# A change to a kernel

A Trainium2 kernel in raw Bass. Each change is traced through the code before it is run; then its result is given, and at the end why.

## The inputs

The reference program's inputs, by name, type and shape:

~~~text
L0_attn_inp: float32 [1, 1024, 256]
L0_attn_rms_w: float32 [256]
L0_attn_w_qkv: float32 [256, 6144]
L0_attn_k_pos: float32 [32, 64, 64]
L0_attn_v_pos: float32 [32, 64, 64]
L0_attn_kc_w: float32 [32, 64, 64, 64]
L0_attn_kc_b: float32 [32, 64]
L0_attn_vc_w: float32 [32, 64, 64, 64]
L0_attn_vc_b: float32 [32, 64]
L0_attn_mem_kv: float32 [2, 32, 4, 64]
L0_attn_w_comb: float32 [256, 96]
L0_attn_b_comb: float32 [96]
L0_attn_w_out: float32 [2048, 256]
L0_ffn_w1: float32 [1024, 256]
L0_ffn_b1: float32 [1024]
L0_ffn_w2: float32 [256, 1024]
L0_ffn_b2: float32 [256]
~~~

## The kernel

This version passes the check below. Parts that the changes do not touch are left out, as marked.

~~~python
from contextlib import ExitStack
import concourse.bass as bass
from concourse import mybir
F32 = mybir.dt.float32
F32R = mybir.dt.float32r
ALU = mybir.AluOpType
ACT = mybir.ActivationFunctionType
AX = mybir.AxisListType
P = 128
S, DIM, H, DH = 1024, 256, 32, 64
W = 128
CBS = 64
NB = S // CBS
T = S // P
KT = DIM // P
NP = H // 2
DFF = 1024
FT = DFF // P
SCALE = DH ** -0.5
NEG = -1e30
LN_EPS, RMS_EPS, Q_EPS = 1e-5, 1.1920929e-07, 1e-8
WARM = 18
ROUND = 1.5 * 2 ** 23
PRO_ITEMS = ([f"xr{j}" for j in range(4)] + ["k0", "k1", "v0", "v1", "q0", "q1", "g0", "g1"]
             + [f"xn{j}" for j in range(4)] + ["t0", "t1"])
FFN_ITEMS = [f"h{g}_{f}" for g in range(2) for f in range(FT)]
FFN_OUT = [f"f{g}_{j}" for g in range(2) for j in range(2)]
ORDER = PRO_ITEMS + [x for g in range(2) for x in FFN_ITEMS[g * FT:(g + 1) * FT] + FFN_OUT[g * 2:g * 2 + 2]]
RING0 = len(ORDER)
PAIR_ITEMS = ["k0", "k1", "v0", "v1", "q0", "q1", "c0", "c1", "t0", "t1", "y0", "y1", "y2", "y3"]
LAST_ITEMS = ["c0", "c1", "y0", "y1", "y2", "y3"]
RING_PER_PAIR = len(PAIR_ITEMS)
assert RING0 % 2 == 0 and all(int(x[-1]) % 2 == n % 2 for n, x in enumerate(ORDER))
def layer(nc, inp, rms_w, proj_d, pos_d, conv_d, bias_d, w_comb, b_comb, w_out, w1_d, b1, w2_d, b2, out):
    with ExitStack() as ctx:
        def sb(name, shape, dtype=F32, at=ctx):
            return at.enter_context(nc.sbuf_tensor(name, shape, dtype))
        def sem(name):
            return ctx.enter_context(nc.semaphore(name))
        acc = sb("acc", [P, T, DIM])
        xr_h = sb("xr_h", [P, KT, S], F32R)
        xr_l = sb("xr_l", [P, KT, S], F32R)
        pw_h = sb("pw_h", [P, KT, 3, P], F32R)
        pw_l = sb("pw_l", [P, KT, 3, P], F32R)
        pos_T = sb("pos_T", [P, NP, 2, CBS])
        with ExitStack() as early:
            raw = sb("raw", [P, 8192], at=early)
        with ExitStack() as early:
            g_h = sb("g_h", [P, FT, 512], F32R, at=early)
            g_l = sb("g_l", [P, FT, 512], F32R, at=early)
        conv_w = [sb(f"conv_w{s}", [P, CBS, 2 * DH]) for s in (1, 0)][::-1]
        proj_w = [sb(f"proj_w{s}", [P, KT, 3, P]) for s in range(2)]
        out_w = [sb(f"out_w{s}", [P, DIM]) for s in range(2)]
        conv_b = [sb(f"conv_b{s}", [P, DH]) for s in range(2)]
        with ExitStack() as early:
            xn_h = sb("xn_h", [P, KT, S], F32R, at=early)
            xn_l = sb("xn_l", [P, KT, S], F32R, at=early)
        kqv1 = sb("kqv1", [P, 3, S])
        prob = sb("prob", [P, 4, 2, 2 * W])
        k_T = [sb("k_T0", [P, S]), kqv1[:, 0]]
        q_T = [sb("q_T0", [P, S]), kqv1[:, 1]]
        v_T = sb("v_T", [P, S])
        v_tok = [sb("v_tok0", [P, T, P]), kqv1[:, 2].rearrange("p (t n) -> p t n", t=T)]
        kvb = sb("kvb", [P, CBS, 64])
        s_neg = sb("s_neg", [P, 2, 2, 2 * W])
        with ExitStack() as early:
            xr_xn = sb("xr_xn", [P, T, DIM], at=early)
            xr_T = sb("xr_T", [P, KT, S], at=early)
        with ExitStack() as early:
            w1_T = sb("w1_T", [P, KT, DFF], F32R, at=early)
            w2_T = sb("w2_T", [P, FT, DIM], F32R, at=early)
        turned_o = sb("turned_o", [P, 2, 2, 4 * P])
        prob_T = turned_o[:, 0].rearrange("p a (c n) -> p a c n", c=4)
        o_T = turned_o[:, 1]
        ncol = sb("ncol", [P, T, 2])
        lsum = sb("lsum", [P, T, 2])
        rinv = sb("rinv", [P, T, 2])
        rloc = sb("rloc", [P, T, 2])
        gate_p = sb("gate_p", [P, 2, T, 2])
        gate = sb("gate", [P, NP, 2, T, 2])
        c_s = sb("c_s", [P, T, 2, NB])
        c_e = sb("c_e", [P, T, 2, NB])
        c_f = sb("c_f", [P, T, 2 * NB])
        c_p = sb("c_p", [P, T, 3, 2 * NB], F32R)
        c_m = sb("c_m", [P, T * 2])
        c_l = sb("c_l", [P, T * 2])
        c_r = sb("c_r", [P, T * 2])
        c_g = sb("c_g", [P, T * 2])
        pc_T = sb("pc_T", [P, S], F32R)
        conv_s = sb("conv_s", [P, DH])
        cs_T = sb("cs_T", [P, 2 * P])
        ck_bd = sb("ck_bd", [P, 2 * NB])
        cv_f = sb("cv_f", [P, P])
        cv_bd = sb("cv_bd", [P, P], F32R)
        ident = sb("ident", [P, P])
        sel = sb("sel", [P, 64])
        sel_v = sb("sel_v", [P, 3, 32])
        ones = sb("ones", [P, P])
        mask_l = sb("mask_l", [P, 2, W])
        mask_c = sb("mask_c", [P, T, NB])
        block_m = sb("block_m", [P, 2, DH])
        rms_c = sb("rms_c", [P, KT])
        b1_c = sb("b1_c", [P, FT])
        b2_r = sb("b2_r", [P, DIM])
        bc_r = sb("bc_r", [P, 3 * H])
        wcomb = sb("wcomb", [P, KT, 3 * H])
        stat = sb("stat", [P, 8, T])
        wstat = sb("wstat", [P, 12])
        unused = sb("unused", [P, 2])
        sig = sb("sig", [P, T, 3 * H])
        xr = xc = xr_xn
        w1_s = raw[:, 0:2048].rearrange("p (k f) -> p k f", k=KT)
        w2_s = raw[:, 2048:4096].rearrange("p (f e) -> p f e", f=FT)
        w_abs = s_neg[:].rearrange("p a b c -> p (a b c)")
        g_f = [t[:, 512 * m:512 * m + 512] for t in (w_abs, v_T) for m in range(2)]
        bn = sb("bn", [P, T, 6])
        mv = sb("mv", [P, T, 2])
        bank = [ctx.enter_context(nc.psum_tensor(f"bank{n}", [P, 512], F32)) for n in range(8)]
        ring, p_conv, p_sim, p_pt, p_o = bank[0:2], bank[2], bank[3:5], [bank[5], bank[7]], bank[6]
        ck_ps = p_conv[:, 128:160]
        cv_ps = p_conv[0:96, 192:256]
        cst_ps = p_conv[:, 256:512]
        csim_ps = p_conv[:, 256:512].rearrange("p (j g h n) -> p g j h n", j=2, g=4, h=2)
        x_in = [sem(f"x_in{g}") for g in range(4)]
        rms_in, small_in, w12_in, pos_in = sem("rms_in"), sem("small_in"), sem("w12_in"), sem("pos_in")
        proj_in = [sem(f"proj_in{s}") for s in range(2)]
        conv_in = [sem(f"conv_in{s}") for s in range(2)]
        bias_in = [sem(f"bias_in{s}") for s in range(2)]
        outw_in = [sem(f"outw_in{s}") for s in range(2)]
        consts = sem("consts")
        xr_ready, xn_ready = sem("xr_ready"), sem("xn_ready")
        rt_in, rt_out = sem("rt_in"), sem("rt_out")
        dch = sem("dch")
        pch = sem("pch")
        wabs, wsum, wtot, wq_ready, wt_ready = sem("wabs"), sem("wsum"), sem("wtot"), sem("wq_ready"), sem("wt_ready")
        wscale, b2_added = sem("wscale"), sem("b2_added")
        glog, gexp, gates = sem("glog"), sem("gexp"), sem("gates")
        filled = [sem(f"ring_filled{n}") for n in range(2)]
        emptied = [sem(f"ring_emptied{n}") for n in range(2)]
        bd2_ready, bd_ready, conv_done, conv_evac = sem("bd2_ready"), sem("bd_ready"), sem("conv_done"), sem("conv_evac")
        csT_done, csT_evac = sem("csT_done"), sem("csT_evac")
        sel_done, ckcv, csim_done = sem("sel_done"), sem("ckcv"), sem("csim_done")
        csim_read, cs_ready, ce_ready, pc_ready = sem("csim_read"), sem("cs_ready"), sem("ce_ready"), sem("pc_ready")
        w_split = sem("w_split")
        xr_T_ready, x_split = sem("xr_T_ready"), [sem(f"x_split{n}") for n in range(2)]
        xn_h_ready, gh_ready, g_split = sem("xn_h_ready"), sem("gh_ready"), sem("g_split")
        cchain, lchain = sem("cchain"), sem("lchain")
        sim_done, sim_read, exp_done = sem("sim_done"), sem("sim_read"), sem("exp_done")
        r_ready, p_ready, pt_done, pt_evac = sem("r_ready"), sem("p_ready"), sem("pt_done"), sem("pt_evac")
        pv_done, o_evac = sem("pv_done"), sem("o_evac")
        step_begun, split_begun = sem("step_begun"), sem("split_begun")
        stored = sem("stored")
        FREE_EXP, FREE_PT, FREE_PV, FREE_BANK = 4, 4, 2, 1
        def wait_filled(eng, k):
            eng.wait_ge(filled[k % 2], k // 2 + 1)
        def pro(name):
            return ORDER.index(name)
        class Pair:
            def __init__(self, i, s):
                self.i, self.s, self.p = i, s, i * 2 + s
                self.nxt = None if s == -1 else (1 - s)
                self.nxt_use = i + s
            def ordinal(self, name, items=PAIR_ITEMS):
                return self.p * (RING_PER_PAIR // 2) + (RING0 // 2 + items.index(name) // 2 + 1)
        def ring_wait_free(pe, b, ordinal):
            pe.wait_ge(emptied[b], ordinal - 1)
        block = ctx.enter_context(nc.Block())
        @block.sync
        def _(sp):
            def load_proj(q, s):
                sp.dma_start(proj_w[s][:], proj_d[bass.ds(q, 1)].rearrange("a c k j n -> (a c) k j n")).then_inc(proj_in[s], 16)
            def load_conv(q, s):
                src = conv_d[bass.ds(q, 1)].rearrange("a c t n -> (a c) t n")
                for m in range(4):
                    sp.dma_start(conv_w[s][:, 16 * m:16 * m + 16], src[:, 16 * m:16 * m + 16]).then_inc(conv_in[s], 16)
            def load_bias(q, s):
                sp.dma_start(conv_b[s][0:64], bias_d[bass.ds(q, 1)].rearrange("a r n -> (a r) n")).then_inc(bias_in[s], 16)
            def load_outw(q, s):
                sp.dma_start(out_w[s][:], w_out[bass.ds(q * P, P)]).then_inc(outw_in[s], 16)
            for g in range(4):
                sp.dma_start(acc[:, 2 * g:2 * g + 2], inp[0, 256 * g:256 * g + 256].rearrange("(b p) c -> p b c", p=P)).then_inc(x_in[g], 16)
            sp.dma_start(rms_c[:], rms_w.rearrange("(k p) -> p k", p=P), allow_slow_non_contiguous=True).then_inc(rms_in, 16)
            load_proj(0, 0)
            sp.dma_start(pos_T[:], pos_d).then_inc(pos_in, 16)
            sp.dma_start(w1_s, w1_d).then_inc(w12_in, 16)
            sp.dma_start(w2_s, w2_d).then_inc(w12_in, 16)
            sp.dma_start(b1_c[:], b1.rearrange("(f p) -> p f", p=P), allow_slow_non_contiguous=True).then_inc(small_in, 16)
            sp.dma_start(b2_r[:], b2.partition_broadcast(P)).then_inc(small_in, 16)
            sp.dma_start(bc_r[:], b_comb.partition_broadcast(P)).then_inc(small_in, 16)
            sp.dma_start(wcomb[:], w_comb.rearrange("(k p) n -> p k n", p=P)).then_inc(small_in, 16)
            load_conv(0, 0)
            sp.wait_ge(consts, 1)
            load_bias(0, 0)
            load_outw(0, 0)
            load_proj(1, 1)
            load_bias(1, 1)
            load_outw(1, 1)
            sp.wait_ge(filled[1], pro("f1_1") // 2 + 1)
            load_conv(1, 1)
            def pair(i, s):
                p = i * 2 + s
                sp.wait_ge(filled[1], p * (RING_PER_PAIR // 2) + (RING0 // 2 - 4))
                load_proj(p + 2, s)
                sp.wait_ge(conv_evac, p + 1)
                load_conv(p + 2, s)
                load_bias(p + 2, s)
                sp.wait_ge(filled[1], p * (RING_PER_PAIR // 2) + (RING0 // 2 + RING_PER_PAIR // 2))
                load_outw(p + 2, s)
            for i in range(NP // 2 - 1):
                pair(i, 0)
                pair(i, 1)
            for m in range(4):
                sp.wait_ge(emptied[m % 2], (NP - 1) * (RING_PER_PAIR // 2) + (RING0 // 2 + LAST_ITEMS.index(f"y{m}") // 2 + 1))
                sp.dma_start(out[0, 256 * m:256 * m + 256].rearrange("(b p) c -> p b c", p=P),
                             acc[:, 2 * m:2 * m + 2]).then_inc(stored, 16)
            sp.wait_ge(stored, 64)
        @block.gpsimd
        def _(pool):
            n = [0]
            def link(ins):
                n[0] += 1
                ins.then_inc(pch, 1)
                pool.wait_ge(pch, n[0])
# ... lines 224 to 232 left out
            def split_weights(slot, use, q):
                split_high(slot, use, 0)
                split_high(slot, use, 1)
                split_low(slot, q, 0)
                split_low(slot, q, 1)
            def split_high(slot, use, kt):
                if kt == 0:
                    pool.wait_ge(proj_in[slot], (use + 1) * 16)
                    pool.sem_inc(split_begun, 1)
                pool.tensor_copy(out=pw_h[:, kt], in_=proj_w[slot][:, kt]).then_inc(w_split, 1)
            def split_low(slot, q, kt):
                pool.wait_ge(w_split, q * 4 + (kt + 2))
                pool.tensor_tensor(out=pw_l[:, kt], in0=proj_w[slot][:, kt], in1=pw_h[:, kt], op=ALU.subtract).then_inc(w_split, 1)
                if kt == KT - 1:
                    pool.wait_ge(w_split, q * 4 + 4)
# ... lines 248 to 252 left out
            link(pool.memset(block_m[:], 1.0))
            link(pool.tensor_tensor(out=sel[:], in0=ident[:, 0:64], in1=ident[:, 64:128], op=ALU.add))
            link(pool.tensor_copy(out=sel_v[:], in_=sel[:, 32:64].unsqueeze(1).broadcast_to([P, 3, 32])))
            link(pool.affine_select(out=mask_l[:, 0], in_=mask_l[:, 0], compare_op=ALU.is_ge, fill=NEG, base=0,
# ... lines 257 to 281 left out
            def build(q, slot, kv):
                for h in range(2):
                    r = slice(64 * h, 64 * h + 64)
                    src = (k_T[slot] if kv == 0 else v_T)[r, 0:512].rearrange("p (n t) -> p t n", t=CBS)
                    pos = pos_T[r, bass.ds(q, 1), kv].rearrange("p a t -> p (a t)").unsqueeze(2).broadcast_to([64, CBS, NB // 2])
                    c = 32 * kv + 16 * h
                    pool.tensor_tensor(out=kvb[r, :, c:c + NB // 2], in0=src, in1=pos, op=ALU.add).then_inc(bd_ready, 1)
                    pool.wait_ge(bd_ready, q * 4 + (2 * kv + h + 1))
            pool.wait_ge(emptied[0], pro("v0") // 2 + 1)
# ... lines 291 to 296 left out
            for m in range(4):
                pool.tensor_tensor(out=acc[:, 2 * m:2 * m + 2], in0=acc[:, 2 * m:2 * m + 2], in1=b2b, op=ALU.add).then_inc(b2_added, 1)
            pool.wait_ge(b2_added, 4)
            pool.wait_ge(filled[1], pro("q1") // 2 + 1)
            split_weights(1, 0, 1)
            def pair(i, s, prep, split):
                pr = Pair(i, s)
                def scale(b):
                    lo = 0 if b else W
                    pool.wait_ge(r_ready, pr.p * T + (b + 1))
                    pool.tensor_tensor(out=prob[:, b % 4, :, lo:], in0=prob[:, b % 4, :, lo:],
                                       in1=rloc[:, b].unsqueeze(2).broadcast_to([P, 2, 2 * W - lo]), op=ALU.mult).then_inc(p_ready, 1)
                scale(0)
                scale(1)
                if prep:
                    pool.wait_ge(conv_done, pr.p + 1)
# ... lines 313 to 315 left out
                    build(pr.p + 1, pr.nxt, 1)
                scale(2)
                scale(3)
                if split:
                    pool.wait_ge(filled[1], pr.ordinal("q1"))
                    split_high(s, i + 1, 0)
                    split_high(s, i + 1, 1)
                scale(4)
                scale(5)
                if split:
                    split_low(s, pr.p + 2, 0)
                    split_low(s, pr.p + 2, 1)
                scale(6)
                scale(7)
            for i in range(NP // 2 - 1):
                pair(i, 0, True, True)
                pair(i, 1, True, True)
            pair(NP // 2 - 1, 0, True, False)
            pair(NP // 2 - 1, 1, False, False)
        @block.tensor
        def _(pe):
            def item_pro(name, fn):
                k = pro(name)
                if k >= 2:
                    pe.wait_ge(emptied[k % 2], k // 2)
                fn(ring[k % 2]).then_inc(filled[k % 2], 1)
            def tr4(blocks):
                def f(ps):
                    for j, a in enumerate(blocks):
                        w = a.shape[0]
                        last = pe.transpose(ps[:, j * w:(j + 1) * w], a, ident[0:w, 0:w])
                    return last
                return f
            def project(j, half):
                def f(ps):
                    parts = [(w, x, kt) for kt in range(KT) for w, x in ((pw_h, xr_h), (pw_l, xr_h), (pw_h, xr_l))]
                    for n, (w, x, kt) in enumerate(parts):
                        last = pe.matmul(ps[:], w[:, kt, j, :], x[:, kt, half * 512:half * 512 + 512],
                                         start=(n == 0), stop=(n == len(parts) - 1))
                    return last
                return f
            def v_back(half):
                return tr4([v_T[:, (4 * half + j) * P:(4 * half + j + 1) * P] for j in range(4)])
            def conv(slot, t0, t1):
                for t in range(t0, t1):
                    for kv in range(2):
                        g = 64 * (t % 2) + 32 * kv
                        last = pe.matmul(p_conv[g:g + 32, 0:64], kvb[:, t, 32 * kv:32 * kv + 32],
                                         conv_w[slot][:, t, 64 * kv:64 * kv + 64],
                                         start=(t < 2), stop=(t >= CBS - 2), skip_group_check=True,
                                         tile_position=(0, g))
                return last
# ... lines 368 to 387 left out
                def f(ps, g=g):
                    for j in range(4):
                        for kt in range(KT):
                            last = pe.matmul(ps[:, j * 96:(j + 1) * 96], xr_T[:, kt, (4 * g + j) * P:(4 * g + j + 1) * P],
                                             wcomb[:, kt], start=(kt == 0), stop=(kt == KT - 1))
                    return last
# ... lines 394 to 409 left out
                    def f(ps, g=g, ft=ft):
                        for kt in range(KT):
                            for x in (xn_h, xn_l):
                                last = pe.matmul(ps[:], w1_T[:, kt, ft * P:(ft + 1) * P], x[:, kt, g * 512:g * 512 + 512],
                                                 start=(kt == 0 and x is xn_h), stop=(kt == KT - 1 and x is xn_l))
                        return last
                    item_pro(f"h{g}_{ft}", f)
                for j in range(2):
                    def f(ps, g=g, j=j):
                        for m in range(2):
                            for ft in range(FT):
                                if g == j == m == ft == 0:
                                    pe.wait_ge(wt_ready, 2)
                                if j == m == 0:
                                    pe.wait_ge(g_split, FT * g + ft + 1)
                                for x in (g_h, g_l):
                                    last = pe.matmul(ps[:, m * DIM:(m + 1) * DIM], x[:, ft, (2 * j + m) * P:(2 * j + m + 1) * P],
                                                     w2_T[:, ft], start=(ft == 0 and x is g_h), stop=(ft == FT - 1 and x is g_l))
                        return last
                    item_pro(f"f{g}_{j}", f)
            def sims(p, s, step):
                if p + step:
                    pe.wait_ge(sim_read, p * T + 2 * step)
                for b in (2 * step, 2 * step + 1):
                    lo = (b - 1) * W if b else 0
                    for h in range(2):
                        r = slice(64 * h, 64 * h + 64)
                        last = pe.matmul(p_sim[h][:, (b % 2) * 256 + (0 if b else W):(b % 2 + 1) * 256],
                                         q_T[s][r, b * P:(b + 1) * P], k_T[s][r, lo:(b + 1) * W],
                                         start=True, stop=True, skip_group_check=True)
                    last.then_inc(sim_done, 1)
            def pair(i, s, prep):
                pr = Pair(i, s)
                p, nx = pr.p, pr.nxt
                def item(name, fn):
                    b = int(name[1]) % 2
                    ring_wait_free(pe, b, pr.ordinal(name, PAIR_ITEMS if prep else LAST_ITEMS))
                    fn(ring[b]).then_inc(filled[b], 1)
                def turn_probs(step):
                    for b in (2 * step, 2 * step + 1):
                        pe.wait_ge(p_ready, p * T + (b + 1))
                        pe.wait_ge(pt_evac, p * T + (b - 1 + FREE_BANK))
                        for h in range(2):
                            for c in range(0 if b else 1, 2):
                                last = pe.transpose(p_pt[b % 2][:, (2 * h + c) * P:(2 * h + c + 1) * P],
                                                    prob[:, b % 4, h, c * W:(c + 1) * W], ident[:])
                        last.then_inc(pt_done, 1)
                def pv(step):
                    for b in (2 * step, 2 * step + 1):
                        pe.wait_ge(pt_evac, p * T + (b + 1 + FREE_BANK))
                        for c in range(0 if b else 1, 2):
                            for h in range(2):
                                last = pe.matmul(p_o[64 * h:64 * h + 64, (b % 4) * P:(b % 4 + 1) * P],
                                                 v_tok[s][:, b - 1 + c, 64 * h:64 * h + 64], prob_T[:, b % 2, 2 * h + c, :],
                                                 start=False, stop=True, skip_group_check=True)
                        last.then_inc(pv_done, 1)
                def comp_out(half):
                    pe.wait_ge(emptied[half], pr.ordinal(f"c{half}", PAIR_ITEMS if prep else LAST_ITEMS))
                    pe.wait_ge(o_evac, p * 2 + (half + FREE_BANK))
                    pe.matmul(p_o[:], cv_bd[:], pc_T[:, half * 512:half * 512 + 512], start=True, stop=False,
                              skip_group_check=True)
                def y(j):
                    half = j // 2
                    def f(ps):
                        for m in range(2):
                            c = (2 * (j % 2) + m) * P
                            last = pe.matmul(ps[:, m * DIM:(m + 1) * DIM], o_T[:, half, c:c + P], out_w[s][:], start=True, stop=True)
                        return last
                    pe.wait_ge(o_evac, p * 2 + (half + 1 + FREE_BANK))
                    pe.wait_ge(outw_in[s], (i + 1) * 16)
                    item(f"y{j}", f)
# ... lines 481 to 497 left out
                for j in range(2):
                    last = pe.transpose(p_conv[:, 256 + j * P:256 + (j + 1) * P], cs_T[:, j * P:(j + 1) * P], ident[:])
                last.then_inc(csim_done, 1)
                if prep:
# ... lines 502 to 508 left out
                    def f(ps, half=half):
                        for j in range(4):
                            last = pe.transpose(ps[0:96, j * P:(j + 1) * P],
                                                c_p[:, 4 * half + j].rearrange("p a n -> p (a n)").bitcast(F32), ident[:])
                        return last
# ... lines 514 to 537 left out
                y(0)
                y(1)
                turn_probs(3)
                if prep:
                    conv(nx, 48, CBS).then_inc(conv_done, 1)
                pv(3)
                if prep:
                    sims(p + 1, nx, 0)
                y(2)
                y(3)
            pe.wait_ge(consts, 4)
            for b in range(2):
                pe.wait_ge(emptied[b], pro(f"q{b}") // 2 + 1)
            sims(0, 0, 0)
            for i in range(NP // 2 - 1):
                pair(i, 0, True)
                pair(i, 1, True)
            pair(NP // 2 - 1, 0, True)
            pair(NP // 2 - 1, 1, False)
        @block.scalar
        def _(act):
            def item_pro(name):
                k = pro(name)
                assert k % 2 == 0
                act.wait_ge(filled[0], k // 2 + 1)
                return ring[0]
            def take(name, slot, ps):
                if name == "k0":
                    return act.copy(k_T[slot][:, 0:512], ps[:])
                if name == "v0":
                    return act.copy(v_T[:, 0:512], ps[:])
                if name == "q0":
                    return act.mul(q_T[slot][:, 0:512], ps[:], SCALE)
                if name == "t0":
                    return act.copy(v_tok[slot][:, 0:4].rearrange("p b n -> p (b n)"), ps[:])
                return act.copy(pc_T[0:96, 0:512], ps[0:96, :])
            def load_table(func):
                act.activation(unused[:, 0:1], unused[:, 1:2], func)
            act.wait_ge(consts, 1)
            load_table(ACT.Sqrt)
            for r in range(2):
                act.wait_ge(rt_in, r + 1)
                act.activation(stat[:, 4 + r], stat[:, 2 + r], ACT.Sqrt).then_inc(rt_out, 1)
            act.wait_ge(rms_in, 16)
            for kt in range(KT):
                ps = item_pro(f"xr{2 * kt}")
                act.activation(xr_T[:, kt, 0:512], ps[:], ACT.Copy, scale=rms_c[:, kt:kt + 1]).then_inc(xr_T_ready, 1)
                act.activation(xr_h[:, kt, 0:512], ps[:], ACT.Copy, scale=rms_c[:, kt:kt + 1]).then_inc(emptied[0], 1)
            def abs_sums(n, w_s):
                act.wait_ge(w12_in, 32)
                for half in range(2):
                    part = w_s[:, half:half + 1] if n == 0 else w_s[:, 4 * half:4 * half + 4]
                    if n + half:
                        act.wait_ge(wabs, 2 * n + half)
                    act.activation(w_abs.rearrange("p (a b) -> p a b", a=part.shape[1]), part, ACT.Abs,
                                   accum_out=wstat[:, 4 + 2 * n + half:5 + 2 * n + half]).then_inc(wabs, 1)
            act.wait_ge(consts, 3)
            abs_sums(0, w1_s)
            take("k0", 0, item_pro("k0")).then_inc(emptied[0], 1)
            abs_sums(1, w2_s)
            take("v0", 0, item_pro("v0")).then_inc(emptied[0], 1)
            take("q0", 0, item_pro("q0")).then_inc(emptied[0], 1)
            ps = item_pro("g0")
            act.copy(sig[:, 0:4].rearrange("p b n -> p (b n)"), ps[:, 0:384]).then_inc(emptied[0], 1)
            load_table(ACT.Gelu)
            for kt in range(KT):
                for half in range(2):
                    wait_filled(act, pro(f"xn{2 * kt + half}"))
                    act.copy(xn_h[:, kt, 512 * half:512 * half + 512], ring[half][:]).then_inc(xn_h_ready, 1)
            take("t0", 0, item_pro("t0")).then_inc(emptied[0], 1)
            for n_w, (w_T, w_s) in enumerate(((w1_T, w1_s), (w2_T, w2_s))):
                act.wait_ge(wq_ready, n_w + 1)
                if n_w == 0:
                    act.wait_ge(filled[1], pro("xn3") // 2 + 1)
                else:
                    act.wait_ge(filled[1], pro("g1") // 2 + 1)
                act.activation(w_T[:], w_s, ACT.Copy, bias=-ROUND).then_inc(wt_ready, 1)
            act.wait_ge(small_in, 64)
            act.wait_ge(bd_ready, 4)
            for g in range(2):
                for ft in range(FT):
                    k = pro(f"h{g}_{ft}")
                    n = FT * g + ft
                    wait_filled(act, k)
                    if n >= 4:
                        act.wait_ge(g_split, n - 3)
                    act.activation(g_f[ft % 4], ring[k % 2][:], ACT.Gelu, bias=b1_c[:, ft:ft + 1]).then_inc(emptied[k % 2], 1)
                    if ft % 2 == 0:
                        act.wait_ge(emptied[0], k // 2 + 1)
                        act.copy(g_h[:, ft], g_f[ft % 4]).then_inc(gh_ready, 1)
            act.wait_ge(glog, 1)
            act.activation(sig[:], sig[:], ACT.Exp, scale=-1.0).then_inc(gexp, 1)
            def exps(p, b):
                lo = 0 if b else W
                act.wait_ge(sim_read, p * T + (b + 1))
                act.wait_ge(pt_done, p * T + (b + 1))
                for h in range(2):
                    act.activation(prob[:, b % 4, h, lo:], s_neg[:, b % 2, h, lo:], ACT.Exp, bias=ncol[:, b, h:h + 1],
                                   scale=-1.0, accum_out=lsum[:, b, h:h + 1]).then_inc(exp_done, 1)
            def pair(i, s, prep):
                pr = Pair(i, s)
                p = pr.p
                def evac(name):
                    act.wait_ge(filled[0], pr.ordinal(name, PAIR_ITEMS if prep else LAST_ITEMS))
                    take(name, s if name == "c0" else pr.nxt, ring[0]).then_inc(emptied[0], 1)
                def turned(b):
                    act.wait_ge(pt_done, p * T + (b + 1 + FREE_PT))
                    act.wait_ge(pv_done, p * T + (b - 1 + FREE_PV))
                    src = p_pt[b % 2][:].rearrange("p (a n) -> p a n", a=4)
                    which = slice(0, 4) if b else slice(1, 4, 2)
                    act.copy(prob_T[:, b % 2, which], src[:, which]).then_inc(pt_evac, 1)
                def second_half(name):
                    act.wait_ge(filled[1], pr.ordinal(name))
                    if name == "k1":
                        act.wait_ge(bd2_ready, p * 4 + 6)
                        last = act.copy(k_T[pr.nxt][:, 512:1024], ring[1][:])
                    elif name == "v1":
                        last = act.copy(v_T[:, 512:1024], ring[1][:])
                    else:
                        last = act.mul(q_T[pr.nxt][:, 512:1024], ring[1][:], SCALE)
                    last.then_inc(emptied[1], 1)
                if prep:
                    evac("k0")
                act.wait_ge(csT_done, p + 1)
                act.copy(cs_T[:], cst_ps).then_inc(csT_evac, 1)
                if prep:
                    second_half("k1")
                    evac("v0")
                act.wait_ge(cs_ready, p + 1)
                act.activation(c_e[:], c_s[:], ACT.Exp).then_inc(ce_ready, 1)
                if prep:
                    second_half("v1")
                exps(p, 2)
                if prep:
                    evac("q0")
                exps(p, 3)
                if prep:
                    second_half("q1")
                turned(0)
                turned(1)
                evac("c0")
                if prep:
                    evac("t0")
                exps(p, 4)
                exps(p, 5)
                turned(2)
                turned(3)
                exps(p, 6)
                exps(p, 7)
                for b in range(4, T):
                    turned(b)
                if prep:
                    exps(p + 1, 0)
                    exps(p + 1, 1)
            act.wait_ge(consts, 4)
            exps(0, 0)
            exps(0, 1)
            for i in range(NP // 2 - 1):
                load_table(ACT.Exp)
                pair(i, 0, True)
                pair(i, 1, True)
            pair(NP // 2 - 1, 0, True)
            pair(NP // 2 - 1, 1, False)
        @block.vector
        def _(dve):
            n = [0]
            def link(ins):
                n[0] += 1
                ins.then_inc(dch, 1)
                dve.wait_ge(dch, n[0])
            def item_pro(name):
                k = pro(name)
                dve.wait_ge(filled[k % 2], k // 2 + 1)
                return ring[k % 2]
            for b in range(T):
                if b % 2 == 0:
                    dve.wait_ge(x_in[b // 2], 16)
                last = dve.bn_stats(out=bn[:, b], in_=acc[:, b])
            link(last)
            for b in range(T):
                last = dve.bn_aggr(out=mv[:, b], in_=bn[:, b])
            link(last)
            var = mv[:, :, 1]
            dve.tensor_scalar(stat[:, 2], var, LN_EPS, None, ALU.add).then_inc(rt_in, 1)
            dve.wait_ge(rt_out, 1)
            link(dve.reciprocal(stat[:, 6], stat[:, 4]))
            link(dve.tensor_tensor(out=stat[:, 0], in0=stat[:, 6], in1=stat[:, 6], op=ALU.mult))
            link(dve.tensor_tensor(out=stat[:, 1], in0=stat[:, 0], in1=var, op=ALU.mult))
            dve.tensor_scalar(stat[:, 3], stat[:, 1], RMS_EPS, None, ALU.add).then_inc(rt_in, 1)
            dve.wait_ge(rt_out, 2)
            link(dve.reciprocal(stat[:, 7], stat[:, 5]))
            link(dve.tensor_tensor(out=stat[:, 0], in0=stat[:, 7], in1=stat[:, 6], op=ALU.mult))
            for b in range(T):
                dve.tensor_scalar(xr[:, b], acc[:, b], mv[:, b, 0:1], stat[:, 0, b:b + 1], ALU.subtract, ALU.mult).then_inc(xr_ready, 1)
            def take(name, slot, ps):
                if name == "k1":
                    return dve.tensor_copy(k_T[slot][:, 512:1024], ps[:])
                if name == "v1":
                    return dve.tensor_copy(v_T[:, 512:1024], ps[:])
                if name == "q1":
                    return dve.tensor_scalar(q_T[slot][:, 512:1024], ps[:], SCALE, None, ALU.mult)
                if name == "t1":
                    return dve.tensor_copy(v_tok[slot][:, 4:8].rearrange("p b n -> p (b n)"), ps[:])
                return dve.tensor_copy(pc_T[0:96, 512:1024], ps[0:96, :])
            def build(q, kv, ps):
                for h in range(2):
                    r = slice(64 * h, 64 * h + 64)
                    pos = pos_T[r, bass.ds(q, 1), kv].rearrange("p a t -> p (a t)").unsqueeze(2).broadcast_to([64, CBS, NB // 2])
                    c = 32 * kv + 16 * h + NB // 2
                    dve.tensor_tensor(out=kvb[r, :, c:c + NB // 2], in0=ps[r, :].rearrange("p (n t) -> p t n", t=CBS),
                                      in1=pos, op=ALU.add).then_inc(bd2_ready, 1)
            dve.wait_ge(rms_in, 16)
            for kt in range(KT):
                ps = item_pro(f"xr{2 * kt + 1}")
                dve.tensor_scalar(xr_T[:, kt, 512:1024], ps[:], rms_c[:, kt:kt + 1], None, ALU.mult).then_inc(xr_T_ready, 1)
                dve.tensor_scalar(xr_h[:, kt, 512:1024], ps[:], rms_c[:, kt:kt + 1], None, ALU.mult).then_inc(emptied[1], 1)
            dve.wait_ge(xr_T_ready, 4)
            for b in range(2):
                dve.wait_ge(emptied[b], pro(f"xr{2 + b}") // 2 + 1)
            for kt in range(KT):
                dve.tensor_tensor(out=xr_l[:, kt, 0:512], in0=xr_T[:, kt, 0:512], in1=xr_h[:, kt, 0:512],
                                  op=ALU.subtract).then_inc(x_split[0], 1)
            for b in range(T):
                dve.tensor_scalar(xc[:, b], acc[:, b], mv[:, b, 0:1], stat[:, 6, b:b + 1], ALU.subtract, ALU.mult).then_inc(xn_ready, 1)
            dve.wait_ge(consts, 3)
            dve.wait_ge(pos_in, 16)
            def prep0(name):
                ps = item_pro(name)
                if name in ("k1", "v1"):
                    build(0, int(name == "v1"), ps)
                take(name, 0, ps).then_inc(emptied[1], 1)
            prep0("k1")
            dve.wait_ge(wabs, 4)
            for j in range(2):
                dve.tensor_tensor(out=wstat[:, j:j + 1], in0=wstat[:, 4 + 2 * j:5 + 2 * j], in1=wstat[:, 5 + 2 * j:6 + 2 * j],
                                  op=ALU.add).then_inc(wsum, 1)
            prep0("v1")
            dve.wait_ge(wtot, 1)
            link(dve.tensor_scalar(wstat[:, 2:4], p_pt[1][:, 0:2], 1.0 / (DFF * DIM), Q_EPS, ALU.mult, ALU.max))
            dve.reciprocal(wstat[:, 8:10], wstat[:, 2:4]).then_inc(wscale, 1)
            prep0("q1")
            dve.wait_ge(small_in, 64)
            ps = item_pro("g1")
            dve.tensor_copy(sig[:, 4:8].rearrange("p b n -> p (b n)"), ps[:, 0:384]).then_inc(emptied[1], 1)
            def ternary(n_w, w_s):
                dve.wait_ge(wscale, 1)
                link(dve.tensor_scalar(w_s, w_s, wstat[:, 8 + n_w:9 + n_w], 1.0, ALU.mult, ALU.min))
                dve.tensor_scalar(w_s, w_s, -1.0, ROUND, ALU.max, ALU.add).then_inc(wq_ready, 1)
            ternary(0, w1_s)
            for kt in range(KT):
                for half in range(2):
                    ps = item_pro(f"xn{2 * kt + half}")
                    c = slice(512 * half, 512 * half + 512)
                    dve.wait_ge(xn_h_ready, 2 * kt + half + 1)
                    dve.tensor_tensor(out=xn_l[:, kt, c], in0=ps[:], in1=xn_h[:, kt, c], op=ALU.subtract).then_inc(emptied[half], 1)
            prep0("t1")
            ternary(1, w2_s)
            for b in range(2):
                dve.wait_ge(emptied[b], pro(f"g{b}") // 2 + 1)
            dve.tensor_tensor(out=sig[:], in0=sig[:], in1=bc_r[:].unsqueeze(1).broadcast_to([P, T, 3 * H]), op=ALU.add).then_inc(glog, 1)
            def conv_out(q, slot, use):
                dve.wait_ge(conv_done, q + 1)
                dve.wait_ge(bias_in[slot], (use + 1) * 16)
                dve.tensor_tensor(out=conv_s[:], in0=p_conv[:, 0:64], in1=conv_b[slot][:], op=ALU.add).then_inc(conv_evac, 1)
            conv_out(0, 0, 0)
            dve.wait_ge(b2_added, 4)
            for g in range(2):
                for ft in range(FT):
                    n_h = FT * g + ft
                    dve.wait_ge(emptied[ft % 2], pro(f"h{g}_{ft}") // 2 + 1)
                    if ft % 2:
                        link(dve.tensor_copy(g_h[:, ft], g_f[ft % 4]))
                    else:
                        dve.wait_ge(gh_ready, n_h // 2 + 1)
                    dve.tensor_tensor(out=g_l[:, ft], in0=g_f[ft % 4], in1=g_h[:, ft], op=ALU.subtract).then_inc(g_split, 1)
                for j in range(2):
                    ps = item_pro(f"f{g}_{j}")
                    a = acc[:, 4 * g + 2 * j:4 * g + 2 * j + 2].rearrange("p b c -> p (b c)")
                    dve.tensor_tensor(out=a, in0=a, in1=ps[:], op=ALU.add).then_inc(emptied[pro(f"f{g}_{j}") % 2], 1)
            dve.wait_ge(gexp, 1)
            link(dve.tensor_scalar(sig[:], sig[:], 1.0, None, ALU.add))
            link(dve.reciprocal(sig[:], sig[:]))
            sg = sig[:].rearrange("p b (q h k) -> p q b h k", h=2, k=3)
            dve.tensor_tensor(out=gate[:, :, 0], in0=sg[:, :, :, :, 0], in1=sg[:, :, :, :, 1], op=ALU.add).then_inc(gates, 1)
            dve.tensor_copy(gate[:, :, 1], sg[:, :, :, :, 2]).then_inc(gates, 1)
            dve.wait_ge(gates, 2)
            CCHAIN, LCHAIN = 9, 8
            def scores(p, b):
                c0 = 0 if b else 1
                dve.wait_ge(sim_done, p * T + (b // 2 * 2 + 2))
                dve.wait_ge(exp_done, (p * T + b) * 2 + 2)
                dve.sem_inc(step_begun, 1)
                for h in range(2):
                    ins = dve.tensor_tensor_reduce(
                        out=s_neg[:, b % 2, h, c0 * W:].rearrange("p (c j) -> p c j", j=W),
                        in0=p_sim[h][:, (b % 2) * 256 + c0 * W:(b % 2 + 1) * 256].rearrange("p (c j) -> p c j", j=W),
                        in1=mask_l[:, c0:], scale=-1.0, scalar=-NEG * 2, op0=ALU.add, op1=ALU.min,
                        accum_out=ncol[:, b, h:h + 1])
                ins.then_inc(sim_read, 1)
            def pair(i, s, prep):
                pr = Pair(i, s)
                p = pr.p
                c, l = [0], [0]
                def link_c(ins):
                    c[0] += 1
                    ins.then_inc(cchain, 1)
                    dve.wait_ge(cchain, p * CCHAIN + c[0])
                def build_half(name):
                    if name == "k1":
                        dve.wait_ge(filled[1], pr.ordinal(name))
                        build(p + 1, 0, ring[1])
                    else:
                        dve.wait_ge(emptied[1], pr.ordinal(name))
                        build(p + 1, 1, v_T[:, 512:1024])
                def evac(name):
                    dve.wait_ge(filled[1], pr.ordinal(name, PAIR_ITEMS if prep else LAST_ITEMS))
                    take(name, s if name == "c1" else pr.nxt, ring[1]).then_inc(emptied[1], 1)
                def row_scale(b):
                    l[0] += 1
                    dve.wait_ge(exp_done, (p * T + b) * 2 + (2 + FREE_EXP))
                    dve.reciprocal(rinv[:, b], lsum[:, b]).then_inc(lchain, 1)
                    dve.wait_ge(lchain, p * LCHAIN + l[0])
                    dve.tensor_tensor(out=rloc[:, b], in0=rinv[:, b], in1=gate_p[:, 0, b], op=ALU.mult).then_inc(r_ready, 1)
                def y_add(j):
                    dve.wait_ge(filled[j % 2], pr.ordinal(f"y{j}", PAIR_ITEMS if prep else LAST_ITEMS))
                    a = acc[:, 2 * j:2 * j + 2].rearrange("p b c -> p (b c)")
                    dve.tensor_tensor(out=a, in0=a, in1=ring[j % 2][:], op=ALU.add).then_inc(emptied[j % 2], 1)
                def o_out(half):
                    dve.wait_ge(pv_done, p * T + (4 * half + 4 + FREE_PV))
                    dve.tensor_copy(o_T[:, half], p_o[:]).then_inc(o_evac, 1)
                dve.wait_ge(sel_done, p + 1)
                for h in range(2):
                    dve.tensor_copy(ck_bd[64 * h:64 * h + 64, 16 * h:16 * h + 16], ck_ps[64 * h:64 * h + 64, 16 * h:16 * h + 16])
                link_c(dve.tensor_tensor(out=cv_f[0:96].rearrange("p (h o) -> p h o", h=2), in0=cv_ps.unsqueeze(1).broadcast_to([96, 2, DH]),
                                         in1=block_m[0:96], op=ALU.mult))
                link_c(dve.tensor_copy(cv_bd[0:96], cv_f[0:96]))
                dve.tensor_tensor(out=cv_bd[64:96], in0=cv_f[64:96], in1=cv_bd[64:96], op=ALU.subtract).then_inc(ckcv, 1)
                link_c(dve.tensor_copy(gate_p[:].rearrange("p a b c -> p (a b c)"), gate[:, bass.ds(p, 1)].rearrange("p q a b c -> p (q a b c)")))
                row_scale(0)
                row_scale(1)
                if prep:
                    build_half("k1")
                dve.wait_ge(csim_done, p + 1)
                dve.tensor_tensor(out=c_s[:], in0=csim_ps, in1=mask_c[:].unsqueeze(2).broadcast_to([P, T, 2, NB]), op=ALU.add).then_inc(csim_read, 1)
                dve.wait_ge(csim_read, p + 1)
                cs2 = c_s[:].rearrange("p b h n -> p (b h) n")
                link_c(dve.tensor_reduce(c_m[:], cs2, AX.X, ALU.max))
                dve.tensor_tensor(out=cs2, in0=cs2, in1=c_m[:].unsqueeze(2).broadcast_to([P, 2 * T, NB]), op=ALU.subtract).then_inc(cs_ready, 1)
                scores(p, 2)
                scores(p, 3)
                dve.wait_ge(ce_ready, p + 1)
                ce2 = c_e[:].rearrange("p b h n -> p (b h) n")
                link_c(dve.tensor_reduce(c_l[:], ce2, AX.X, ALU.add))
                link_c(dve.reciprocal(c_r[:], c_l[:]))
                link_c(dve.tensor_tensor(out=c_g[:], in0=c_r[:], in1=gate_p[:, 1].rearrange("p b h -> p (b h)"), op=ALU.mult))
                link_c(dve.tensor_tensor(out=c_f[:].rearrange("p b (h n) -> p (b h) n", h=2), in0=ce2,
                                         in1=c_g[:].unsqueeze(2).broadcast_to([P, 2 * T, NB]), op=ALU.mult))
                link_c(dve.tensor_copy(c_p[:, :, 0:3:2], c_f[:].unsqueeze(2).broadcast_to([P, T, 2, 2 * NB])))
                dve.tensor_tensor(out=c_p[:, :, 1], in0=c_f[:], in1=c_p[:, :, 0], op=ALU.subtract).then_inc(pc_ready, 1)
                row_scale(2)
                row_scale(3)
                evac("c1")
                if prep:
                    build_half("v1")
                scores(p, 4)
                scores(p, 5)
                if prep:
                    evac("t1")
                row_scale(4)
                row_scale(5)
                scores(p, 6)
                scores(p, 7)
                o_out(0)
                row_scale(6)
                row_scale(7)
# ... lines 913 to 925 left out
            scores(0, 1)
            for i in range(NP // 2 - 1):
                pair(i, 0, True)
                pair(i, 1, True)
            pair(NP // 2 - 1, 0, True)
            pair(NP // 2 - 1, 1, False)
_INS = ["L0_attn_inp", "L0_attn_rms_w", "proj", "pos", "conv", "bias", "L0_attn_w_comb", "L0_attn_b_comb",
        "L0_attn_w_out", "w1", "L0_ffn_b1", "w2", "L0_ffn_b2"]
def laid_out(inputs):
    import numpy as _np
    a = {name: _np.asarray(value) for name, value in inputs.items()}
    a["proj"] = a["L0_attn_w_qkv"].reshape(KT, P, 3, NP, P).transpose(3, 1, 0, 2, 4)
    pos = _np.stack([a["L0_attn_k_pos"], a["L0_attn_v_pos"]])
    a["pos"] = pos.reshape(2, NP, 2, CBS, DH).transpose(2, 4, 1, 0, 3).reshape(P, NP, 2, CBS)
    conv = _np.stack([a["L0_attn_kc_w"], a["L0_attn_vc_w"]])
    a["conv"] = conv.transpose(1, 3, 4, 0, 2).reshape(NP, P, CBS, 2 * DH)
    bias = _np.zeros((NP, 2, 2, NB, DH), a["L0_attn_kc_b"].dtype)
    for kv, name in enumerate(("L0_attn_kc_b", "L0_attn_vc_b")):
        bias[:, kv] = a[name].reshape(NP, 2, 1, DH)
    a["bias"] = bias.reshape(NP, 64, DH)
    a["w1"] = a["L0_ffn_w1"].T.reshape(KT, P, DFF).transpose(1, 0, 2)
    a["w2"] = a["L0_ffn_w2"].T.reshape(FT, P, DIM).transpose(1, 0, 2)
    return a
def kernel(**inputs):
# ... lines 950 to 955 left out
    data = laid_out(inputs)
    for name in _INS:
        a = _np.ascontiguousarray(data[name])
        arrays[f"in_{name}_dram"] = a
        args.append(nc.dram_tensor(f"in_{name}_dram", a.shape, _mybir.dt.from_np(a.dtype), kind="ExternalInput").ap())
    args.append(nc.dram_tensor("out_0_dram", (1, S, DIM), F32, kind="ExternalOutput").ap())
# ... lines 962 to 965 left out
~~~

## The check

Each version is built for the chip and then run in the instruction-level simulator with its race detector on. The run must end, and the outputs must be finite and agree with the reference within bounds. A version can fail by a data race, a semaphore race, a deadlock, NaN or inf, wrong values, a read of memory that it has not written, or a refusal by the build. The simulator fills memory that was never written with NaN and refuses most reads of bytes that still belong to an earlier tile.

## Change 1, to the kernel above

~~~diff
--- before.py
+++ after.py
@@ -77,7 +77,7 @@
         rinv = sb("rinv", [P, T, 2])
         rloc = sb("rloc", [P, T, 2])
         gate_p = sb("gate_p", [P, 2, T, 2])
-        gate = sb("gate", [P, NP, 2, T, 2])
+        cs_T = sb("cs_T", [P, 2 * P])
         c_s = sb("c_s", [P, T, 2, NB])
         c_e = sb("c_e", [P, T, 2, NB])
         c_f = sb("c_f", [P, T, 2 * NB])
@@ -86,9 +86,9 @@
         c_l = sb("c_l", [P, T * 2])
         c_r = sb("c_r", [P, T * 2])
         c_g = sb("c_g", [P, T * 2])
+        keeps_w2_T_clear = sb("keeps_w2_T_clear", [P, 96])
         pc_T = sb("pc_T", [P, S], F32R)
         conv_s = sb("conv_s", [P, DH])
-        cs_T = sb("cs_T", [P, 2 * P])
         ck_bd = sb("ck_bd", [P, 2 * NB])
         cv_f = sb("cv_f", [P, P])
         cv_bd = sb("cv_bd", [P, P], F32R)
@@ -113,6 +113,7 @@
         w2_s = raw[:, 2048:4096].rearrange("p (f e) -> p f e", f=FT)
         w_abs = s_neg[:].rearrange("p a b c -> p (a b c)")
         g_f = [t[:, 512 * m:512 * m + 512] for t in (w_abs, v_T) for m in range(2)]
+        gate = sb("gate", [P, NP, 2, T, 2])
         bn = sb("bn", [P, T, 6])
         mv = sb("mv", [P, T, 2])
         bank = [ctx.enter_context(nc.psum_tensor(f"bank{n}", [P, 512], F32)) for n in range(8)]
@@ -625,8 +626,13 @@
                     if ft % 2 == 0:
                         act.wait_ge(emptied[0], k // 2 + 1)
                         act.copy(g_h[:, ft], g_f[ft % 4]).then_inc(gh_ready, 1)
-            act.wait_ge(glog, 1)
-            act.activation(sig[:], sig[:], ACT.Exp, scale=-1.0).then_inc(gexp, 1)
+                if g == 0:
+                    load_table(ACT.Exp)
+                    act.wait_ge(glog, 1)
+                    act.activation(sig[:], sig[:], ACT.Exp, scale=-1.0).then_inc(gexp, 1)
+                    act.wait_ge(gexp, 1)
+                    act.activation(sig[:], sig[:], ACT.Copy, bias=1.0).then_inc(gexp, 1)
+                    load_table(ACT.Gelu)
             def exps(p, b):
                 lo = 0 if b else W
                 act.wait_ge(sim_read, p * T + (b + 1))
@@ -810,16 +816,18 @@
                     else:
                         dve.wait_ge(gh_ready, n_h // 2 + 1)
                     dve.tensor_tensor(out=g_l[:, ft], in0=g_f[ft % 4], in1=g_h[:, ft], op=ALU.subtract).then_inc(g_split, 1)
+                if g == 0:
+                    dve.wait_ge(gexp, 2)
+                    link(dve.reciprocal(sig[:, 0:4], sig[:, 0:4]))
                 for j in range(2):
                     ps = item_pro(f"f{g}_{j}")
                     a = acc[:, 4 * g + 2 * j:4 * g + 2 * j + 2].rearrange("p b c -> p (b c)")
                     dve.tensor_tensor(out=a, in0=a, in1=ps[:], op=ALU.add).then_inc(emptied[pro(f"f{g}_{j}") % 2], 1)
-            dve.wait_ge(gexp, 1)
-            link(dve.tensor_scalar(sig[:], sig[:], 1.0, None, ALU.add))
-            link(dve.reciprocal(sig[:], sig[:]))
-            sg = sig[:].rearrange("p b (q h k) -> p q b h k", h=2, k=3)
-            dve.tensor_tensor(out=gate[:, :, 0], in0=sg[:, :, :, :, 0], in1=sg[:, :, :, :, 1], op=ALU.add).then_inc(gates, 1)
-            dve.tensor_copy(gate[:, :, 1], sg[:, :, :, :, 2]).then_inc(gates, 1)
+                if g == 0:
+                    link(dve.reciprocal(sig[:, 4:8], sig[:, 4:8]))
+                    sg = sig[:].rearrange("p b (q h k) -> p q b h k", h=2, k=3)
+                    dve.tensor_tensor(out=gate[:, :, 0], in0=sg[:, :, :, :, 0], in1=sg[:, :, :, :, 1], op=ALU.add).then_inc(gates, 1)
+                    dve.tensor_copy(gate[:, :, 1], sg[:, :, :, :, 2]).then_inc(gates, 1)
             dve.wait_ge(gates, 2)
             CCHAIN, LCHAIN = 9, 8
             def scores(p, b):
~~~

### Trace

1. The hunks in order.
- Hunk 1 takes `gate` out from behind `gate_p` and puts `cs_T` there.
- Hunk 2 adds `keeps_w2_T_clear` [P, 96] before `pc_T` and removes the old `cs_T`.
- Hunk 3 allocates `gate` after `sig`, before `bn`.
- Hunk 4 (scalar) moves the Exp on `sig` to the end of FFN group 0, adds a Copy with `bias=1.0` and a second `gexp` increment, with two `load_table` calls around the work.
- Hunk 5 (vector) waits `gexp` 2 inside group 0, splits the reciprocal in two, moves the `gate` writes before group 1, and drops the vector add of 1.0.

2. Layout, hunks 1 and 2. Let B be the base after `s_neg`. The early pair `xr_xn`, `xr_T` covers B..B+8192 and B+8192..B+16384. `w1_T` and `w2_T` cover the same two ranges. After them `turned_o` takes 0..8192, `ncol` 8192, `lsum` 8256, `rinv` 8320, `rloc` 8384, `gate_p` 8448..8576. These are unchanged.
Before the change, `gate` was 8576..10624, `c_s` to 11648, `c_e` to 12672, `c_f` to 13696, `c_p` to 16768, the four small ones to 17024, and then came `pc_T`.
Now `cs_T` is 8576..9600, `c_s` to 10624, `c_e` to 11648, `c_f` to 12672, `c_p` to 15744, `c_m`, `c_l`, `c_r`, `c_g` to 16000, `keeps_w2_T_clear` (384 bytes) to 16384, and `pc_T` 16384..20480.

3. Does `pc_T` touch `w2_T` or `xr_T`? Its rows 96..127 are never written by `take("c0")` or `take("c1")`, yet `comp_out` reads all 128 rows, so an early fill is needed; it would lie in left-out pool lines. An overlap would let `w2_T` overwrite that fill. The filler ends at exactly B+16384, where `w2_T` ends, and every size involved is a multiple of 64 bytes. `ck_bd`, `cv_f` and `cv_bd` follow `pc_T` and are clear too.

4. Which buffers newly lie under `w2_T`? They are `cs_T` and `c_m`..`c_g`. The last reads of `w2_T` are the matmuls of item `f1_1`. `c_m` is written by the vector engine after `item_pro("f1_1")` in its own order, and that item waits for `filled` from the last such matmul. `c_l`, `c_r` and `c_g` come later still.

5. `cs_T` is written by `act.copy(cs_T[:], cst_ps)` after `act.wait_ge(csT_done, p + 1)`. The tensor lines that raise `csT_done` are left out. The order closes without them: before pair 0 the scalar engine runs `exps(0, 0)`, which waits `sim_read` 1. The vector engine raises that in its `scores`, which follow the add of `f1_1` (one call sits in left-out lines, `scores(0, 1)` is printed). So `w2_T` is dead, and `xr_T` was dead before it. The copy fills all 256 columns on all partitions before the transposes read them. Any early fill of `cs_T` would be in unseen lines, but its full-width copy needs none.

6. `c_s`, `c_e`, `c_f` and `c_p` only shift inside the same region. Their first writers are in pair 0 (`csim_done`, `ce_ready`), after the same point. No earlier printed writer exists.

7. Why must `gate` move? It is now written before group 1, while `w2_T` is still needed by `f1_0` and `f1_1`. At its old 8576..10624 that would destroy weights. The new place follows `sig`, above the early regions and outside every alias, so the write is harmless.

8. Space. Up to `s_neg` the sum is 170496 bytes. `pc_T` ends at 190976, `block_m` at 196096. `rms_c` through `mv`, with `gate`, adds 7904, giving about 204000. The Trainium skill's SBUF page gives about 208 KiB usable, 212992. The margin is near 9 KB and the growth is 384 bytes.

9. Scalar side. The trips ft = 0..7 of g = 0 run as before; ft = 7 waits `g_split` 4. Then come `load_table(ACT.Exp)` and `act.wait_ge(glog, 1)`. The vector engine raises `glog` before `conv_out(0, 0, 0)` and the FFN loop, after waiting for both evacuations `g0` and `g1`, so `sig` is complete. The wait sits after all eight group-0 activations and its producer needs none of them.

10. Is the in-place chain ordered? Exp raises `gexp` to 1, and `act.wait_ge(gexp, 1)` stands before the Copy, which matters because a same-engine read after write needs a semaphore. The Copy raises it to 2. Both increments come from one engine and the second is issued only after the wait on the first, so neither the wait for 1 nor the wait for 2 has an alternative source.

11. Operands of the Copy. ACTIVATE computes `func(scale * in + bias)`, so this gives exp(-x) + 1.0. A float bias on Copy already appears in `act.activation(w_T[:], w_s, ACT.Copy, bias=-ROUND)`. The result equals the removed `tensor_scalar(... 1.0, None, ALU.add)`. `load_table` touches only `unused`. Gelu's table is requested again before group 1, and later `exps` are Exp activations whose table the build loads, so a missing hint costs no correctness.

12. Does the new vector wait deadlock? At `dve.wait_ge(gexp, 2)` the vector engine has issued all eight group-0 splits, so `g_split` reaches 8. The scalar engine needs at most `g_split` 4 and `h0_7` filled. PE needs for `h0_7` only `emptied[1]` from the scalar engine. Nothing up to `gexp` 2 needs the `f0_0` or `f0_1` evacuation. PE fills `f0_0` and `f0_1` in the meantime; `h1_0` waits for the vector add of `f0_0`, which comes after the first reciprocal. No cycle forms.

13. Reciprocals. `sig[:, 0:4]` is inverted and linked; the adds of `f0_0` and `f0_1` touch `acc` and the ring only; then `sig[:, 4:8]` is inverted and linked. Each block is inverted exactly once. `link` counts its own `dch` increments in program order, so one link more or fewer keeps its targets right. The `gate` writes read `sig` only after both links, with the scalar writes covered by `gexp` 2.

14. `gate` readers. `dve.wait_ge(gates, 2)` remains after the loop. The two increments occur once, under `g == 0`. The copy to `gate_p` in pair 0 comes later on the same engine. The removed `gexp` 1 wait leaves no other consumer, and no later code writes `sig`.

15. Weighing. The riskiest new access is the scalar write of `cs_T` over old `w2_T` bytes, closed by `act.wait_ge(sim_read, p * T + (b + 1))` in `exps(0, 0)`, whose producer follows `f1_1`. The next is the early `gate` write, closed by its new allocation behind `sig`. The remaining doubt is in left-out setup lines. The forecast is a pass.

Verdict before the run: it passes the check (chance of passing: 91 in 100).

### Result

The version passed the check. It also gave the right result on a Trainium2 chip.

## Why change 1 passed

A near version read memory that it had not written, or went out of bounds:

~~~text
RuntimeError: Attempt to read data for sbuf tensor w2_T (id: 36) accessed memory that's potentially conflicting with
  - gate (line 37, 
~~~

From that version to this one:

~~~diff
--- before.py
+++ after.py
@@ -78,5 +78,5 @@
         rloc = sb("rloc", [P, T, 2])
         gate_p = sb("gate_p", [P, 2, T, 2])
-        gate = sb("gate", [P, NP, 2, T, 2])
+        cs_T = sb("cs_T", [P, 2 * P])
         c_s = sb("c_s", [P, T, 2, NB])
         c_e = sb("c_e", [P, T, 2, NB])
@@ -87,7 +87,7 @@
         c_r = sb("c_r", [P, T * 2])
         c_g = sb("c_g", [P, T * 2])
+        keeps_w2_T_clear = sb("keeps_w2_T_clear", [P, 96])
         pc_T = sb("pc_T", [P, S], F32R)
         conv_s = sb("conv_s", [P, DH])
-        cs_T = sb("cs_T", [P, 2 * P])
         ck_bd = sb("ck_bd", [P, 2 * NB])
         cv_f = sb("cv_f", [P, P])
@@ -114,4 +114,5 @@
         w_abs = s_neg[:].rearrange("p a b c -> p (a b c)")
         g_f = [t[:, 512 * m:512 * m + 512] for t in (w_abs, v_T) for m in range(2)]
+        gate = sb("gate", [P, NP, 2, T, 2])
         bn = sb("bn", [P, T, 6])
         mv = sb("mv", [P, T, 2])
~~~

The easiest place to break is `gate`. The change writes it under `if g == 0`, while `w2_T` is still needed by items `f1_0` and `f1_1`. Counted from the end of `s_neg`, `w2_T` covers bytes 8192 to 16384 per partition, and the old place of `gate` was 8576 to 10624, wholly inside it. In the kernel before the change the late write protected it: `gate` was written only after `item_pro("f1_1")`, when no matmul read `w2_T` any more.

The line that keeps the new order right is `gate = sb("gate", [P, NP, 2, T, 2])` placed after `sig`, outside every early region. The near version left it behind `gate_p`. Its message names a read of `w2_T` conflicting with `gate`, which fits the group 1 matmuls, and the placement is what differs.

`cs_T` takes 8576 to 9600 instead. Its printed writer, `act.copy(cs_T[:], cst_ps)`, comes after `exps(0, 0)`, which waits on `sim_read`, and the vector engine's printed scores follow `f1_1`. `keeps_w2_T_clear` starts `pc_T` at exactly 16384; what happens without it was not run.

The rule comes from the message and the code: bytes shared by two tensors may be written through the newer one only after the older tensor's last read of the data that they hold.

The trace in hindsight. The forecast was right. Step 7 decided it, giving the cause that the near version's run shows. Step 6 is false where it says the buffers "only shift inside the same region": `c_p` ran from 13696 to 16768, 384 bytes past the end of `w2_T` at 16384, and now runs from 12672 to 15744, wholly inside; its late writers keep that harmless. For the same reason the list in step 4 of buffers newly under `w2_T` is incomplete: it leaves out the last 384 bytes of `c_p`. The recount gives about 204000 bytes in all, near 9 KB below about 208 KiB, and growth of 384, as step 8 has it. Steps 3 and 5 leaned on left-out lines: a guessed early fill of `pc_T`, the raiser of `csT_done` and one `scores` call. The pass settles the doubt over setup lines for this version; whether the filler is needed stays open.

To carry over. When a write is moved earlier in a kernel whose buffers reuse released space, compute the byte ranges and check that every tensor sharing those bytes has had its last read by the new write point; then check the same for each buffer moved into the vacated place.
